# A change to a kernel

A Trainium2 kernel in raw Bass. Each change is traced through the code before it is run; then its result is given, and at the end why.

## The inputs

From the reference program:

~~~python
kernel_name = 'mk_vit_tower_cls_d2_tok_img768_r4_31c7b2'
~~~

The reference program's inputs, by name, type and shape:

~~~text
x: float32 [32, 3, 128, 128]
cls_tok: float32 [1, 1, 192]
L0_tok_a1_n1g: float32 [147]
L0_tok_a1_n1b: float32 [147]
L0_tok_a1_kqvw: float32 [147, 192]
L0_tok_a1_kqvb: float32 [192]
L0_tok_a1_projw: float32 [64, 64]
L0_tok_a1_projb: float32 [64]
L0_tok_a1_n2g: float32 [64]
L0_tok_a1_n2b: float32 [64]
L0_tok_a1_w1: float32 [64, 64]
L0_tok_a1_b1: float32 [64]
L0_tok_a1_w2: float32 [64, 64]
L0_tok_a1_b2: float32 [64]
L0_tok_a1_w: float32 [32, 64]
L0_tok_a2_n1g: float32 [576]
L0_tok_a2_n1b: float32 [576]
L0_tok_a2_kqvw: float32 [576, 192]
L0_tok_a2_kqvb: float32 [192]
L0_tok_a2_projw: float32 [64, 64]
L0_tok_a2_projb: float32 [64]
L0_tok_a2_n2g: float32 [64]
L0_tok_a2_n2b: float32 [64]
L0_tok_a2_w1: float32 [64, 64]
L0_tok_a2_b1: float32 [64]
L0_tok_a2_w2: float32 [64, 64]
L0_tok_a2_b2: float32 [64]
L0_tok_a2_w: float32 [32, 64]
L0_tok_proj_w: float32 [576, 192]
L0_tok_proj_b: float32 [192]
L0_attn_QW_w: float32 [192, 192]
L0_attn_QW_b: float32 [192]
L0_attn_KW_w: float32 [192, 192]
L0_attn_KW_b: float32 [192]
L0_attn_VW_w: float32 [192, 192]
L0_attn_VW_b: float32 [192]
L0_attn_OW_w: float32 [192, 192]
L0_attn_OW_b: float32 [192]
L0_ffn_ln1_g: float32 [192]
L0_ffn_ln1_b: float32 [192]
L0_ffn_qkv_w: float32 [576, 192]
L0_ffn_proj_w: float32 [192, 192]
L0_ffn_proj_b: float32 [192]
L0_ffn_ln2_g: float32 [192]
L0_ffn_ln2_b: float32 [192]
L0_ffn_gate_w: float32 [8, 192]
L0_ffn_gate_b: float32 [8]
L0_ffn_w1: float32 [8, 768, 192]
L0_ffn_b1: float32 [8, 768]
L0_ffn_w2: float32 [8, 192, 768]
L0_ffn_b2: float32 [8, 192]
L1_attn_A_w1: float32 [192, 384]
L1_attn_A_b1: float32 [384]
L1_attn_A_w2: float32 [384, 16]
L1_attn_A_b2: float32 [16]
L1_attn_B_w1: float32 [192, 384]
L1_attn_B_b1: float32 [384]
L1_attn_B_w2: float32 [384, 16]
L1_attn_B_b2: float32 [16]
L1_attn_C_w1: float32 [192, 384]
L1_attn_C_b1: float32 [384]
L1_attn_C_w2: float32 [384, 16]
L1_attn_C_b2: float32 [16]
L1_attn_d_w1: float32 [192, 192]
L1_attn_d_b1: float32 [192]
L1_attn_d_w2: float32 [192, 192]
L1_attn_d_b2: float32 [192]
L1_attn_D_param: float32 [192]
L1_attn_log_dt: float32 [192]
L1_ffn_Wg: float32 [8, 192]
L1_ffn_bg: float32 [8]
L1_ffn_W1: float32 [8, 469, 192]
L1_ffn_W2: float32 [8, 469, 192]
L1_ffn_W3: float32 [8, 192, 469]
~~~

## The kernel

This version passes the check below. Parts that the changes do not touch are left out, as marked.

~~~python
from contextlib import ExitStack
import concourse.bass as bass
from concourse import mybir
from concourse.alu_op_type import AluOpType as ALU
ACT = mybir.ActivationFunctionType
F32 = mybir.dt.float32
I32, U32 = mybir.dt.int32, mybir.dt.uint32
AX_X = mybir.AxisListType.X
PARTS = 128
BANK = 512
IMAGES, CHANNELS, SIDE = 32, 3, 128
EMB, FEATS = 64, 32
EPS = 1e-5
def dram(ap, offset, dims):
    return bass.AP(ap.tensor, offset, [list(d) for d in dims])
def spread(ap, axis, n):
    shape = list(ap.shape)
    return ap.unsqueeze(axis).broadcast_to(shape[:axis] + [n] + shape[axis:])
# ... lines 19 to 35 left out
class Later:
    KT = [(0, 128), (128, 128), (256, 128), (384, 128), (512, 65)]
    TAPS, DIM_IN = 9, 576
    def __init__(self, nc, ctx, src, w, pw, pb):
# ... lines 40 to 50 left out
        self.X = [st.sbuf(f"X{p}", [PARTS, 4, self.DIM_IN]) for p in range(2)]
# ... lines 52 to 61 left out
    def load_x(self, eng, i, parts):
        for n in parts:
            im, tl, ky = n // 6, n // 3 % 2, n % 3
            eng.dma_start(self.X[i % 2][:, 2 * im + tl, 192 * ky:192 * ky + 192],
# ... lines 66 to 119 left out
        nc, two, three = self.nc, 2 * BANK, 3 * BANK
# ... lines 121 to 143 left out
    def vector(self, dve, ps, hop):
        nc, two, three = self.nc, 2 * BANK, 3 * BANK
# ... lines 146 to 157 left out
            nc.vector.tensor_copy(self.WB[EMB:, FEATS:], ps[EMB:, two + 256:two + 256 + FEATS])
            dve.wait_ge(self.s_brow, 1)
            nc.vector.tensor_copy(self.W[EMB:EMB + 1, 4, 0:3 * EMB], self.brow[0:1, :]).then_inc(self.s_gain, 1)
        elif hop == 1:
            dve.wait_ge(self.s_turn, 1)
            nc.vector.tensor_copy(self.WT[:, 0:4, :].rearrange("p k c -> p (k c)"), ps[:, three:three + BANK])
            nc.vector.tensor_copy(self.WT[:, 4, 0:65], ps[:, two:two + 65]).then_inc(self.s_wt, 1)
        elif hop == 2:
            dve.wait_ge(self.s_feat, 1)
            nc.vector.tensor_copy(self.W[:, 0:4, 3 * EMB:], ps[:, three:three + 8 * FEATS].rearrange("p (k f) -> p k f", k=4))
            nc.vector.tensor_copy(self.W[0:65, 4, 3 * EMB:], ps[0:65, three + 8 * FEATS:three + 10 * FEATS]).then_inc(self.s_wt, 1)
        else:
            dve.wait_ge(self.s_feat, 2)
            nc.vector.tensor_tensor(self.W[:, 0:4, :], self.W[:, 0:4, :], spread(ps[:, two:two + 256], 1, 4), ALU.add)
            nc.vector.tensor_copy(self.W[:, 4, :], ps[:, two + 256:two + 512])
def patches(nc, name, image, rows_c, dst, w, later):
    quads, tiles, steps = 2, 8, IMAGES
    KERN, MAIN, REM, SLOT = 147, 126, 21, 32
    COLS = 256
    EARLY = 2
    IN_DMAS, OUT_DMAS = 4, 4
    IMG = (SIDE + 4) * CHANNELS * SIDE
    LINE = CHANNELS * SIDE
    half = tiles // 2 * PARTS
    with ExitStack() as ctx:
        st = Stage(nc, ctx, name)
        ps = st.psum()
        ident = later.ident
        W = st.sbuf("W", [PARTS, COLS])
        Wrem = st.sbuf("Wrem", [PARTS, COLS])
        projw1 = st.sbuf("projw1", [EMB + 1, EMB + 1])
        w1 = st.sbuf("w1", [PARTS, PARTS])
        w2 = st.sbuf("w2", [PARTS, PARTS])
        b1 = st.sbuf("b1", [PARTS, 1])
        b2 = st.sbuf("b2", [PARTS, EMB])
        mhalf = st.sbuf("mhalf", [PARTS, 8])
        epst = st.sbuf("eps", [PARTS, 8])
        X = [st.sbuf(f"X{p}", [PARTS, 21, 35]) for p in range(2)]
        H = st.sbuf("H", [PARTS, tiles, MAIN])
        R = st.sbuf("R", [PARTS, tiles, SLOT])
        stats = st.sbuf("stats", [PARTS, tiles, 6])
        mv = st.sbuf("mv", [PARTS, tiles, 2])
        rstd = st.sbuf("rstd", [PARTS, tiles])
        v1 = [st.sbuf(f"v1{p}", [PARTS, tiles, EMB + 1]) for p in range(2)]
        mask = st.sbuf("mask", [PARTS, 4])
        BDz = later.BDz
        names = ("x_in0", "x_in1", "out0", "out1", "copied0", "copied1", "border", "edge", "zero", "ones", "load", "gate",
                 "stat", "aggr", "eps1", "rstd1", "tail", "norm", "tr", "tm0", "tm1", "rem", "th0", "th1", "tails", "kq0", "kq1",
                 "sq0", "sq1", "v0", "v1", "xd0", "xd1", "z0", "z1", "exp", "kv", "kvp", "ke", "kvs", "same", "qt", "rq", "kp", "kps", "num", "den", "rden", "ymul", "y", "yb",
                 "stat2", "aggr2", "eps2", "rstd2", "norm2", "yt", "yts", "m1", "gelu", "m2", "fin")
        s = {n: st.sem(n) for n in names}
        def twice(each, i, p):
            return each * (i - p + 2) // 2 if isinstance(i, int) else (i - p) * (each // 2) + each
        def window(p, j):
            return X[p][:, :, 4 * j:4 * j + 7]
        def windows(p, r0, n):
            return bass.AP(X[p][:].tensor, 35 * r0, [list(X[p][:].ap[0]), [4, tiles], [35, n], [1, 7]])
        SPANS = ((2, 33), (0, 35), (0, 35), (0, 34))
        def statistics(dve, i, p):
            wait(dve, s["aggr"], tiles * i)
            dve.wait_ge(s["x_in%d" % p], twice(16 * IN_DMAS, i, p))
            for j in range(tiles):
                nc.vector.bn_stats(stats[:, j, :], window(p, j)).then_inc(s["stat"], 1)
        def aggregate(dve, i):
            dve.wait_ge(s["stat"], tiles * (i + 1))
            wait(dve, s["eps1"], i)
            dve.sem_inc(s["gate"], 1)
            for j in range(tiles):
                nc.vector.bn_aggr(mv[:, j, :], stats[:, j, :]).then_inc(s["aggr"], 1)
        def inverse_root(pool, i, aggr, eps, done, mvt, out):
            pool.wait_ge(s[aggr], tiles * (i + 1))
            nc.gpsimd.tensor_tensor(out[:], mvt[:, :, 1], epst[:], ALU.add).then_inc(s[eps], 1)
            pool.wait_ge(s[eps], i + 1)
            nc.gpsimd.tensor_tensor(out[:], out[:], mhalf[:], ALU.pow).then_inc(s[done], 1)
        def scale(pool, i, p):
            wait(pool, s["norm"], i)
            inverse_root(pool, i, "aggr", "eps1", "rstd1", mv, rstd)
            pool.wait_ge(s["rstd1"], i + 1)
            wait(pool, s["tr"], i)
            nc.gpsimd.tensor_tensor(R[:, :, 1:1 + REM].rearrange("p t (a b) -> p t a b", b=7), windows(p, 18, 3),
                                    spread(spread(rstd[:], 2, 3), 3, 7), ALU.mult).then_inc(s["tail"], 1)
            wait(pool, s["tm0"], i)
            wait(pool, s["tm1"], i)
            nc.gpsimd.tensor_tensor(H[:].rearrange("p t (a b) -> p t a b", b=7), windows(p, 0, 18),
                                    spread(spread(rstd[:], 2, 18), 3, 7), ALU.mult).then_inc(s["norm"], 1)
        def copy(eng, i, p):
            eng.dma_start(dram(rows_c, i * IMG + 2 * LINE, [(SIDE, CHANNELS), (LINE, SIDE), (1, SIDE)]),
                          dram(image, i * (CHANNELS * SIDE * SIDE), [(SIDE * SIDE, CHANNELS), (SIDE, SIDE), (1, SIDE)])).then_inc(s["copied%d" % p], 16)
        def load(eng, i, p):
            wait(eng, s["norm"], i - 1)
            eng.sem_inc(s["load"], 1)
            eng.wait_ge(s["copied%d" % p], twice(16, i, p))
            eng.sem_inc(s["load"], 1)
            for ob, (x0, n) in enumerate(SPANS):
                eng.dma_start(X[p][32 * ob:32 * ob + 32, :, x0:x0 + n],
                              dram(rows_c, i * IMG + 32 * ob - 2 + x0, [(4 * LINE, 32), (SIDE, 21), (1, n)])).then_inc(s["x_in%d" % p], 16)
        with ExitStack() as ctx2:
            s2 = Stage(nc, ctx2, name + "_prep")
            s_w, s_v, s_id, s_small, s_clear, s_mask, s_raw, s_gain, s_mean, s_wide, s_kq, s_kqs, s_feat, s_wb, s_b1, s_row, s_gb, s_pad = (
                s2.sem(n) for n in ("w", "v", "id", "small", "clear", "mask", "raw", "gain", "mean", "wide", "kq", "kqs", "feat", "wb", "b1", "row", "gb", "pad"))
            gb = s2.sbuf("gb", [2, KERN])
            gbp = s2.sbuf("gbp", [2, MAIN + PARTS])
            gbm = s2.sbuf("gbm", [PARTS, 2])
            gbr = s2.sbuf("gbr", [PARTS, 2])
            zeros = s2.sbuf("zeros", [IMAGES, 2 * LINE])
            Bm = s2.sbuf("Bm", [PARTS, PARTS])
            Br = s2.sbuf("Br", [SLOT, PARTS])
            Call = s2.sbuf("Call", [PARTS, PARTS])
            Crem = s2.sbuf("Crem", [PARTS, PARTS])
            C64 = s2.sbuf("C64", [PARTS, PARTS])
            sel = s2.sbuf("sel", [1, PARTS])
            kqvb = s2.sbuf("kqvb", [1, 3 * EMB])
            pbrow = s2.sbuf("pbrow", [1, EMB])
            pbcol = s2.sbuf("pbcol", [EMB, EMB + 1])
            wr2 = s2.sbuf("wr2", [FEATS, 2 * EMB])
            WB = s2.sbuf("WB", [PARTS, 2 * FEATS])
            WT = s2.sbuf("WT", [PARTS, 2, PARTS])
            g2 = s2.sbuf("g2", [PARTS, 1])
            n2b = s2.sbuf("n2b", [PARTS, 1])
            b1r = s2.sbuf("b1r", [PARTS, 1])
            block = ctx2.enter_context(nc.Block())
            NG, NW, NV = 2, 13, 10
            @block.sync
            def _(sp):
                ctx2.enter_context(nc.allow_non_contiguous_dma(reason="columns of a few hundred gains and biases"))
                sp.wait_ge(s_wide, 1)
                for n, frm in enumerate(("n1g", "n1b")):
                    sp.dma_start(gb[n:n + 1, :], dram(w[frm], 0, [(1, 1), (1, KERN)])).then_inc(s_gb, 16)
                for ky in range(7):
                    for r in range(4 if ky == 6 else 1):
                        to = Wrem[SLOT * r + 1:SLOT * r + 1 + REM] if ky == 6 else W[REM * ky:REM * ky + REM]
# ... lines 289 to 317 left out
            def _(pool):
# ... lines 319 to 328 left out
                nc.gpsimd.memset(R[:], 0.0).then_inc(s["ones"], 1)
# ... lines 330 to 332 left out
                nc.gpsimd.memset(R[:, :, 0:1], 1.0).then_inc(s["ones"], 1)
# ... lines 334 to 336 left out
                nc.gpsimd.affine_select(out=mask[:], in_=mask[:], compare_op=ALU.is_ge, fill=0.0, base=0,
                                        pattern=[[-SLOT, 4]], channel_multiplier=1).then_inc(s["ones"], 1)
                pool.wait_ge(s["ones"], 6)
                nc.gpsimd.affine_select(out=mask[:], in_=mask[:], compare_op=ALU.is_ge, fill=0.0, base=SLOT - 1,
                                        pattern=[[SLOT, 4]], channel_multiplier=-1).then_inc(s["ones"], 1)
# ... lines 342 to 344 left out
            def _(dve):
                nc.vector.memset(Wrem[:], 0.0)
# ... lines 347 to 349 left out
                nc.vector.memset(X[0][:], 0.0).then_inc(s["edge"], 1)
                nc.vector.memset(X[1][:], 0.0).then_inc(s["edge"], 1)
# ... lines 352 to 360 left out
                nc.vector.memset(Crem[:].rearrange("p (r c) -> p r c", c=SLOT)[:, :, 1:1 + REM], -1.0 / KERN)
                nc.vector.memset(sel[:].rearrange("p (r c) -> p r c", c=SLOT)[:, :, 0:1], 1.0).then_inc(s_wide, 1)
# ... lines 363 to 365 left out
                nc.vector.tensor_copy(gbp[:, MAIN:].rearrange("p (r s) -> p r s", s=SLOT)[:, :, 1:1 + REM].rearrange("p r (c x) -> p r c x", c=CHANNELS),
                                      spread(taken[:, 6], 1, 4)).then_inc(s_wide, 1)
# ... lines 368 to 371 left out
                nc.vector.tensor_copy(Bm[0:MAIN].rearrange("p (r c) -> p r c", c=SLOT)[:, :, 0], gbm[0:MAIN, 1:2].broadcast_to([MAIN, 4]))
                nc.vector.tensor_copy(Br[:].rearrange("p (r c) -> p r c", c=SLOT)[:, :, 0], gbr[0:SLOT, 1:2].broadcast_to([SLOT, 4])).then_inc(s_wide, 1)
                dve.wait_ge(s_raw, 1)
                nc.vector.tensor_scalar(W[0:MAIN, 0:3 * EMB], W[0:MAIN, 0:3 * EMB], gbm[0:MAIN, 0:1], None, ALU.mult).then_inc(s_gain, 1)
                nc.vector.tensor_scalar(Wrem[:, 0:3 * EMB], Wrem[:, 0:3 * EMB], gbr[:, 0:1], None, ALU.mult).then_inc(s_gain, 1)
# ... lines 377 to 383 left out
                nc.vector.tensor_tensor(Wrem[:, 0:3 * EMB], Wrem[:, 0:3 * EMB], ps[:, 0:3 * EMB], ALU.add).then_inc(s_gain, 1)
# ... lines 385 to 387 left out
                for n, place in enumerate((W[0:MAIN], Wrem[:])):
# ... lines 389 to 399 left out
            def _(pe):
# ... lines 401 to 407 left out
                rem, main = ps[:, 0:3 * EMB], ps[0:MAIN, BANK:BANK + 3 * EMB]
                nc.tensor.matmul(rem, Bm[0:MAIN, :], W[0:MAIN, 0:3 * EMB], start=True, stop=False)
                nc.tensor.matmul(rem, Br[:], Wrem[0:SLOT, 0:3 * EMB], start=False, stop=False)
                nc.tensor.matmul(rem, sel[:], kqvb[:], start=False, stop=False)
                nc.tensor.matmul(rem[:, 2 * EMB:3 * EMB], sel[:], pbrow[:], start=False, stop=False).then_inc(s_raw, 1)
                pe.wait_ge(s_gain, 2)
                nc.tensor.matmul(main, Call[0:MAIN, 0:MAIN], W[0:MAIN, 0:3 * EMB], start=True, stop=False)
                nc.tensor.matmul(main, Call[0:SLOT, 0:MAIN], Wrem[0:SLOT, 0:3 * EMB], start=False, stop=True).then_inc(s_mean, 1)
                nc.tensor.matmul(rem, Crem[0:MAIN, :], W[0:MAIN, 0:3 * EMB], start=False, stop=False)
                nc.tensor.matmul(rem, Crem[0:SLOT, :], Wrem[0:SLOT, 0:3 * EMB], start=False, stop=True).then_inc(s_mean, 1)
# ... lines 418 to 420 left out
                nc.tensor.transpose(ps[:, 4 * BANK:4 * BANK + PARTS], Wrem[:, 0:2 * EMB], ident[:]).then_inc(s_kq, 1)
# ... lines 422 to 433 left out
        RQ = st.sbuf("RQ", [PARTS, BANK])
# ... lines 435 to 440 left out
        one = st.sbuf("one", [PARTS, FEATS])
        same = st.sbuf("same", [PARTS, 4, FEATS])
# ... lines 443 to 454 left out
        def bank(b, n=BANK):
            return ps[:, b * BANK:b * BANK + n]
        KQ = [ps[:, (2 + 2 * q) * BANK:(4 + 2 * q) * BANK].rearrange("p (t c) -> p t c", c=COLS) for q in range(quads)]
# ... lines 458 to 462 left out
        def schedule(eng, body, lag, end=steps):
            first = lag + 2 + lag % 2
            for t in range(first):
                body(t, t % 2)
            with eng.Fori(first, end, 2) as t:
# ... lines 468 to 509 left out
        def _(pool):
            def body(t, p):
# ... lines 512 to 514 left out
                if live(l):
# ... lines 516 to 519 left out
                    nc.gpsimd.tensor_tensor(yb[:], y[:], spread(b2[:], 1, tiles), ALU.add).then_inc(s["yb"], 1)
# ... lines 521 to 524 left out
        def _(dve):
# ... lines 526 to 528 left out
            nc.vector.tensor_copy(same[:], spread(one[:], 1, 4)).then_inc(s["same"], 1)
            def exponent(i, q):
# ... lines 531 to 536 left out
                nc.vector.tensor_tensor(z[:, :, tl, :].rearrange("p a t f -> p t a f"), KQ[q][:, :, 3 * EMB:COLS].rearrange("p t (a f) -> p t a f", a=2),
                                        spread(xd[:, tl, :], 3, FEATS), ALU.subtract).then_inc(s["z%d" % q], 1)
            def keep_kp(i):
                dve.wait_ge(s["kp"], i + 1)
                wait(dve, s["num"], 2 * i)
                nc.vector.tensor_tensor(BD[:], spread(KP, 1, 4), spread(mask[:], 2, EMB + 1), ALU.mult).then_inc(s["kps"], 1)
            def attend(i, p):
# ... lines 544 to 551 left out
                for b in range(2):
                    nc.vector.tensor_tensor(y[:, 4 * b:4 * b + 4, :], NUM[b][:, :, 0:EMB], spread(rden[:, b, :], 2, EMB), ALU.mult).then_inc(s["ymul"], 1)
# ... lines 554 to 564 left out
            def normalise2(i):
                dve.wait_ge(s["rstd2"], i + 1)
                wait(dve, s["yt"], i)
                nc.vector.tensor_tensor(yn[:], y[:], spread(rstd2[:], 2, EMB), ALU.mult).then_inc(s["norm2"], 1)
# ... lines 569 to 596 left out
        def _(act):
            def squares(i, q):
# ... lines 599 to 601 left out
                nc.scalar.activation(sq[:, tl, :, :].rearrange("p t a e -> p t (a e)"), KQ[q][:, :, 0:2 * EMB], ACT.Square,
                                     scale=0.5 ** 0.5).then_inc(s["sq%d" % q], 1)
            def values(i, q, p):
                tl = slice(4 * q, 4 * q + 4)
                act.wait_ge(s["kq%d" % q], i + 1)
                wait(act, s["y"], i - 1)
                if isinstance(i, int) and i == 0:
                    act.wait_ge(s["ones"], 3)
                nc.scalar.copy(v1[p][:, tl, 0:EMB], KQ[q][:, :, 2 * EMB:3 * EMB]).then_inc(s["v%d" % q], 1)
            def body(t, p):
                m, k, l, n = t - 1, t - 2, t - 3, t - 4
                if live(n):
                    act.wait_ge(s["m1"], n + 1)
                    wait(act, s["m2"], n)
                    nc.scalar.activation(G[:].rearrange("p t c -> p (t c)"), bank(0, half), ACT.Gelu, bias=b1[:, 0:1]).then_inc(s["gelu"], 1)
                if live(m):
                    values(m, 0, 1 - p)
                    squares(m, 0)
                if live(k):
                    act.wait_ge(s["kv"], k + 1)
                    wait(act, s["ke"], k)
                    nc.scalar.copy(kvP[:], KV).then_inc(s["kvp"], 1)
                    act.wait_ge(s["qt"], k + 1)
                    wait(act, s["num"], 2 * k)
                    nc.scalar.copy(RQ[:, 256:256 + PARTS * quads], bank(7)[:, 256:256 + PARTS * quads]).then_inc(s["rq"], 1)
                if live(m):
                    squares(m, 1)
                    values(m, 1, 1 - p)
                if live(k):
                    act.wait_ge(s["ke"], k + 1)
                    wait(act, s["kp"], k)
                    nc.scalar.copy(kvT[:].rearrange("p r f -> p (r f)"), KE).then_inc(s["kvs"], 1)
                if live(l):
                    act.wait_ge(s["yt"], l + 1)
                    wait(act, s["m1"], l)
                    nc.scalar.copy(yT[:].rearrange("p t c -> p (t c)"), bank(7, half)).then_inc(s["yts"], 1)
                if live(t):
                    for q in range(quads):
                        act.wait_ge(s["tm%d" % q], t + 1)
                        wait(act, s["kq%d" % q], t)
                        nc.scalar.copy(hT[0:MAIN, q, :], ps[0:MAIN, q * BANK:(q + 1) * BANK]).then_inc(s["th%d" % q], 1)
                    act.wait_ge(s["tr"], t + 1)
                    nc.scalar.copy(RQ[:, 0:256], bank(3)[:, 0:256]).then_inc(s["rem"], 1)
                if live(m):
                    act.wait_ge(s["z0"], m + 1)
                    act.wait_ge(s["z1"], m + 1)
                    wait(act, s["kv"], m)
                    wait(act, s["qt"], m)
                    nc.scalar.activation(kpq[:].rearrange("p a t f -> p (a t f)"), z[:].rearrange("p a t f -> p (a t f)"), ACT.Exp).then_inc(s["exp"], 1)
            schedule(act, body, 4)
        @block.tensor
        def _(pe):
            def turn_tail(i):
                pe.wait_ge(s["tail"], i + 1)
                if isinstance(i, int) and i == 0:
                    pe.wait_ge(s["ones"], 4)
                wait(pe, s["z0"], i)
                for h in range(quads):
                    last = nc.tensor.transpose(bank(3)[:, PARTS * h:PARTS * h + PARTS],
                                               R[:, 4 * h:4 * h + 4, :].rearrange("p t c -> p (t c)"), ident[:])
                last.then_inc(s["tr"], 1)
            def turn_main(i, q):
                pe.wait_ge(s["norm"], i + 1)
                if q == 0:
                    wait(pe, s["gelu"], i - 3)
                else:
                    wait(pe, s["fin"], i - 3)
                for j in range(4):
                    last = nc.tensor.transpose(ps[0:MAIN, q * BANK + PARTS * j:q * BANK + PARTS * j + PARTS], H[:, 4 * q + j, :], ident[:])
                last.then_inc(s["tm%d" % q], 1)
            def add_tails(i, tiles_, first):
                for q, r in tiles_:
                    last = nc.tensor.matmul(KQ[q][:, r, :], RQ[SLOT * r:SLOT * r + SLOT, PARTS * q:PARTS * q + PARTS],
                                            Wrem[SLOT * r:SLOT * r + SLOT, :], start=first, stop=False, skip_group_check=True)
                return last
            def add_mains(i, tiles_):
                for q, j in tiles_:
                    last = nc.tensor.matmul(KQ[q][:, j, :], hT[0:MAIN, q, PARTS * j:PARTS * j + PARTS], W[0:MAIN, :], start=False, stop=True, skip_group_check=True)
                return last
            def first_half(i):
                pe.wait_ge(s["rem"], i + 1)
# ... lines 683 to 689 stand in the diff
                add_mains(i, ((0, 0), (0, 2), (1, 1), (1, 3)))
            def second_half(i):
                add_mains(i, ((0, 1), (0, 3))).then_inc(s["kq0"], 1)
            def last_mains(i):
                add_mains(i, ((1, 2), (1, 0))).then_inc(s["kq1"], 1)
            def keys_values(i, p):
                pe.wait_ge(s["exp"], i + 1)
                wait(pe, s["ymul"], 2 * i - 1)
                for j in range(tiles):
                    r = j % 4
                    last = nc.tensor.matmul(KV[SLOT * r:SLOT * r + SLOT, :], kpq[:, 0, j, :], v1[p][:, j, :], start=(j < 4), stop=(j >= 4))
                last.then_inc(s["kv"], 1)
            def sum_keys(i):
                pe.wait_ge(s["kvp"], i + 1)
                if isinstance(i, int) and i == 0:
                    pe.wait_ge(s["same"], 2)
                nc.tensor.matmul(KE, kvP[:], same[:].rearrange("p r f -> p (r f)"), start=True, stop=True).then_inc(s["ke"], 1)
            def turn_queries(i):
                pe.wait_ge(s["exp"], i + 1)
                wait(pe, s["ymul"], 2 * i)
                for q in range(quads):
                    last = nc.tensor.transpose(bank(7)[:, 256 + PARTS * q:256 + PARTS * q + PARTS],
                                               kpq[:, 1, 4 * q:4 * q + 4, :].rearrange("p t f -> p (t f)"), ident[:])
                last.then_inc(s["qt"], 1)
            def project_keys(i):
                pe.wait_ge(s["kvs"], i + 1)
                nc.tensor.matmul(KP, kvT[:].rearrange("p r f -> p (r f)"), projw1[:], start=True, stop=True).then_inc(s["kp"], 1)
            def numerators(i):
                pe.wait_ge(s["kps"], i + 1)
                pe.wait_ge(s["rq"], i + 1)
                wait(pe, s["yts"], i)
                for q in range(quads):
                    nc.tensor.matmul(NUM[q].rearrange("p t c -> p (t c)"), RQ[:, 256 + PARTS * q:256 + PARTS * q + PARTS], BD[:].rearrange("p r c -> p (r c)"),
                                     start=True, stop=True).then_inc(s["num"], 1)
            def turn_y(i):
                pe.wait_ge(s["norm2"], i + 1)
                pe.wait_ge(s["rq"], upto(i + 2))
                for j in range(tiles // 2):
                    last = nc.tensor.transpose(bank(7)[:, PARTS * j:PARTS * j + PARTS],
                                               yn[:, 2 * j:2 * j + 2, :].rearrange("p t e -> p (t e)"), ident[:])
                last.then_inc(s["yt"], 1)
            def mlp1(i):
                pe.wait_ge(s["yts"], i + 1)
                pe.wait_ge(s["th0"], upto(i + 4))
                if isinstance(i, int):
                    wait(pe, s["gelu"], i)
                nc.tensor.matmul(bank(0, half), w1[:], yT[:].rearrange("p t c -> p (t c)"), start=True, stop=True).then_inc(s["m1"], 1)
            def mlp2(i):
                pe.wait_ge(s["gelu"], i + 1)
                pe.wait_ge(s["th1"], upto(i + 4))
# ... lines 740 to 781 left out
def tokens(nc, later, dst, h0, cls, rows, known, ahead):
    tiles, steps, width = 4, IMAGES // 2, 577
# ... lines 784 to 789 left out
    with ExitStack() as ctx:
# ... lines 791 to 793 left out
        projb, mask, mhalf, epst, X = later.projb, later.mask, later.mhalf, later.epst, later.X
# ... lines 795 to 798 left out
        mv, rstd = pair("mv", [PARTS, tiles, 2]), pair("rstd", [PARTS, tiles])
# ... lines 800 to 817 left out
        names = ("ones", "border", "cls", "stat", "aggr", "eps1", "rstd1", "norm", "t0", "t1", "t2", "t3", "t4", "th0", "th1", "th2", "th3", "th4",
# ... lines 819 to 824 left out
        def bank(b, n=BANK):
            return ps[:, b * BANK:b * BANK + n]
        KQ = ps[:, 2 * BANK:4 * BANK].rearrange("p (t c) -> p t c", c=COLS)
# ... lines 828 to 885 left out
        def _(pool):
# ... lines 887 to 891 left out
            def root(i):
                mvt, out = mv[i % 2], rstd[i % 2]
                pool.wait_ge(s["aggr"], tiles * (i + 1))
                wait(pool, s["norm"], i - 1)
                nc.gpsimd.tensor_tensor(out[:], mvt[:, :, 1], epst[:], ALU.add).then_inc(s["eps1"], 1)
                pool.wait_ge(s["eps1"], i + 1)
                nc.gpsimd.tensor_tensor(out[:], out[:], mhalf[:], ALU.pow).then_inc(s["rstd1"], 1)
# ... lines 899 to 905 left out
            def bias_v(i):
                pool.wait_ge(s["v"], i + 1)
                wait(pool, s["y"], i)
                nc.gpsimd.tensor_tensor(vp[:], v1[:, :, 0:EMB], spread(projb[:], 1, tiles), ALU.add).then_inc(s["vp"], 1)
            def bias_y(i):
                pool.wait_ge(s["y"], i + 1)
                wait(pool, s["fin"], i)
                nc.gpsimd.tensor_tensor(yb[:], y[:], spread(b2[:], 1, tiles), ALU.add).then_inc(s["yb"], 1)
# ... lines 914 to 922 left out
        def _(dve):
            def statistics(i):
                wait(dve, s["aggr"], tiles * i)
                dve.wait_ge(later.s_x[i % 2], 16 * IN_DMAS * (i // 2 + 1))
                for j in range(tiles):
                    for h in range(2):
                        last = nc.vector.bn_stats(stats[:, j, h, :], X[i % 2][:, j, 288 * h:288 * h + 288])
                    last.then_inc(s["stat"], 1)
            def aggregate(i):
                dve.wait_ge(s["stat"], tiles * (i + 1))
                wait(dve, s["norm"], i - 1)
                wait(dve, s["eps1"], i - 1)
                dve.sem_inc(s["gate"], 1)
                for j in range(tiles):
                    nc.vector.bn_aggr(mv[i % 2][:, j, :], stats[:, j, :, :].rearrange("p a b -> p (a b)")).then_inc(s["aggr"], 1)
            def normalise(i):
                dve.wait_ge(s["rstd1"], i + 1)
                wait(dve, s["t2"], i - 1)
                for j in range(tiles):
                    nc.vector.tensor_scalar(hN[i % 2][:, j, :], X[i % 2][:, j, 0:main], mv[i % 2][:, j, 0:1], rstd[i % 2][:, j:j + 1],
                                            ALU.subtract, ALU.mult)
                for j in range(tiles):
                    last = nc.vector.tensor_scalar(hR[i % 2][:, 2 * (j % 2) + j // 2, 0:EMB - 1], X[i % 2][:, j, main:dim - 1], mv[i % 2][:, j, 0:1],
                                                   rstd[i % 2][:, j:j + 1], ALU.subtract, ALU.mult)
                last.then_inc(s["norm"], 1)
            def exponent(i):
# ... lines 949 to 953 left out
                nc.vector.tensor_tensor(z[:].rearrange("p a t f -> p t a f"), KQ[:, :, 3 * EMB:COLS].rearrange("p t (a f) -> p t a f", a=2),
                                        spread(xd[:], 3, FEATS), ALU.subtract).then_inc(s["z"], 1)
            def keep_kp(i):
                dve.wait_ge(s["kp"], i + 1)
                wait(dve, s["num"], i)
                nc.vector.tensor_tensor(BD[:], spread(KP, 1, 4), spread(mask[:], 2, EMB + 1), ALU.mult).then_inc(s["bd"], 1)
            def attend(i):
# ... lines 961 to 967 left out
                nc.vector.tensor_tensor(y[:], NUM[:, :, 0:EMB], spread(rden[:], 2, EMB), ALU.mult).then_inc(s["ymul"], 1)
# ... lines 969 to 1035 left out
        def _(act):
# ... lines 1037 to 1041 left out
            def squares(i):
                act.wait_ge(s["kq"], i + 1)
                wait(act, s["xd"], i)
                nc.scalar.activation(sq[:].rearrange("p t a e -> p t (a e)"), KQ[:, :, 0:2 * EMB], ACT.Square, scale=0.5 ** 0.5).then_inc(s["sq"], 1)
            def values(i):
# ... lines 1047 to 1051 left out
                nc.scalar.copy(v1[:, :, 0:EMB], KQ[:, :, 2 * EMB:3 * EMB]).then_inc(s["v"], 1)
# ... lines 1053 to 1057 left out
            def keep_kv(i):
                act.wait_ge(s["kv"], i + 1)
                wait(act, s["kp"], i)
                nc.scalar.copy(kvT[:].rearrange("p (i r) f -> p i r f", i=2), spread(KV.rearrange("p (i f) -> p i f", f=FEATS), 2, 2)).then_inc(s["kvs"], 1)
# ... lines 1062 to 1101 left out
        def _(pe):
            def turn(i, k):
                if k == 0:
                    wait(pe, s["th3"], upto(i))
                    if not 0 < i <= steps:
                        wait(pe, s["th0"], upto(i))
                elif k == 1:
                    wait(pe, s["th4"], upto(i))
                    if not 0 < i <= steps:
                        wait(pe, s["th1"], upto(i))
# ... lines 1112 to 1116 left out
                elif k == 3:
                    wait(pe, s["th0"], upto(i + 1))
                    if not 0 < i + 1 <= steps:
                        wait(pe, s["th3"], upto(i))
                elif k == 4:
                    wait(pe, s["th1"], upto(i + 1))
# ... lines 1123 to 1132 left out
            def matmuls(i, j):
                if j == 0:
# ... lines 1135 to 1137 left out
                    for h in range(2):
                        for u in range(2):
                            p0 = EMB * u
                            nc.tensor.matmul(KQ[:, h + 2 * u, :], hT[i % 2][p0:p0 + EMB, 4, PARTS * h:PARTS * h + PARTS], W[p0:p0 + EMB, 4, :],
                                             start=(h == 0), stop=False, skip_group_check=True)
                for k in range(4):
                    last = nc.tensor.matmul(KQ[:, j, :], hT[i % 2][:, k, PARTS * j:PARTS * j + PARTS], W[:, k, :], start=False, stop=(k == 3), skip_group_check=True)
# ... lines 1145 to 1302 left out
def attention(nc, name, raw, rows, known, stats, w, wts, second, fetch=None, ahead=None):
    HG = 6
    with ExitStack() as ctx:
# ... lines 1306 to 1315 left out
        with ExitStack() as ctx2:
# ... lines 1317 to 1328 left out
            COLS, NCH, WB, VAT = 416, 5, 4, 3 * PARTS
# ... lines 1330 to 1365 left out
            def _(pe):
# ... lines 1367 to 1415 left out
                for n in range(IMAGES // GROUP):
# ... lines 1417 to 1420 left out
                    for kb in (1, 0):
                        for i in range(GROUP):
# ... lines 1423 to 1426 left out
                            last = nc.tensor.matmul(ps[0:SEQ, bank * BANK + DIM * x:bank * BANK + DIM * x + DIM], xT[rows_, kb, at:at + SEQ],
                                                    W[rows_, kb, VAT:VAT + DIM], start=(kb == 1 and x == 0), stop=(kb == 0 and x == 1), skip_group_check=True)
# ... lines 1429 to 1431 left out
            def _(act):
# ... lines 1433 to 1442 left out
                tail = ps[:, (WB + 2) * BANK:(WB + 2) * BANK + PARTS].rearrange("p (k c) -> p k c", k=2)
                nc.scalar.copy(W[:, 0, 4 * PARTS:], tail[:, 0, :]).then_inc(s_ts, 1)
                for p0 in (0, EMB):
                    nc.scalar.copy(W[p0:p0 + EMB, 1, 4 * PARTS:], tail[0:EMB, 1, :]).then_inc(s_ts, 1)
# ... lines 1447 to 1462 left out
            def _(dve):
# ... lines 1464 to 1477 left out
                for n in range(IMAGES // 4):
                    dve.wait_ge(s_v, 2 * (n + 1))
                    for h in range(2):
                        bank = 2 * (n % 4) + h
                        nc.vector.tensor_tensor(v[:, 4 * n + h:4 * n + 4:2, :], ps[0:SEQ, bank * BANK:bank * BANK + 2 * DIM].rearrange("p (x c) -> p x c", x=2),
                                                spread(vb[:], 1, 2), ALU.add).then_inc(s_vs, 1)
        with ExitStack() as ctx2:
            s2 = Stage(nc, ctx2, name + "_images")
            ps = s2.psum()
            PAIRS, MAIN, SLOTS = IMAGES // 2, SEQ - 1, HEADS
# ... lines 1488 to 1514 left out
            def _(pool):
                for t in range(PAIRS + 3):
# ... lines 1517 to 1521 left out
                    if 0 <= n < PAIRS:
                        pool.wait_ge(s["rs"], n + 1)
                        wait(pool, s["pt"], 3 * (n - 1))
                        nc.gpsimd.tensor_tensor(P[n % 2][:], E[n % 2][:], spread(rs[n % 2][:], 2, SEQ), ALU.mult).then_inc(s["p"], 1)
            @block.vector
            def _(dve):
                last = qT[:].rearrange("p g (i s) -> p g i s", s=SEQ)[:, :, :, MAIN]
                nc.vector.tensor_tensor(lateq[:], spread(last, 3, HG), spread(spread(mask[:], 1, IMAGES), 1, 2), ALU.mult).then_inc(s["lq"], 1)
                for t in range(PAIRS + 5):
# ... lines 1531 to 1543 left out
                    if t < PAIRS:
# ... lines 1545 to 1548 left out
                        nc.vector.tensor_tensor(S[t % 2][:].rearrange("p (j x) k -> p j x k", j=3), bS,
                                                spread(mx[:].rearrange("p (j x) -> p j x", j=3), 3, SEQ), ALU.subtract).then_inc(s["sub"], 1)
                    if t == 1:
# ... lines 1552 to 1554 left out
                        nc.vector.tensor_tensor(lS[:], bR, spread(lmx[:], 2, SEQ), ALU.subtract).then_inc(s["lsub"], 1)
                    if t == 2:
# ... lines 1557 to 1561 left out
                        nc.vector.tensor_tensor(lE[:], lE[:], spread(lrs[:], 2, SEQ), ALU.mult).then_inc(s["lp"], 1)
# ... lines 1563 to 1663 left out
class NormedColumns:
# ... lines 1665 to 1668 left out
    def __init__(self, nc, st, ps, src, rows, xT, ident, xn, affine=None, raw=None, known=None, halves=True):
# ... lines 1670 to 1674 left out
        self.rstd1 = st.sbuf("norm_rstd1", [TILE, NTILE]) if raw is not None else None
        self.rstd = st.sbuf("norm_rstd", [TILE, NTILE])
        self.mhalf = st.sbuf("norm_mhalf", [TILE, NTILE])
        self.gb = st.sbuf("norm_gb", [HALF, 2, 2])
        self.loaded, self.gains, self.ident_done, self.consts, self.stat, self.moment, self.root, self.normed, self.in_psum, self.turned = (
            st.sem("norm_" + n) for n in ("loaded", "gains", "ident", "consts", "stat", "moment", "root", "normed", "in_psum", "turned"))
# ... lines 1681 to 1696 left out
    def roots(self, pool):
        pool.wait_ge(self.consts, 1)
        pool.wait_ge(self.moment, 7 if self.raw is None else 8)
        for n, out in ((2, self.rstd),) if self.raw is None else ((3, self.rstd), (2, self.rstd1)):
            for a, b in self.PIECES:
                self.nc.gpsimd.tensor_tensor(out[:, a:b], self.tmp[:, n, a:b], self.mhalf[:, a:b], ALU.pow).then_inc(self.root, 1)
    def normalise(self, dve, meanwhile=None):
# ... lines 1704 to 1708 left out
        if stats is None:
            stats = self.stats
            for i in range(NTILE):
                nc.vector.bn_stats(stats[:, i, :], frm[:, i, :]).then_inc(self.stat, 1)
            dve.wait_ge(self.stat, NTILE)
# ... lines 1714 to 1719 left out
        for n, (a, b) in enumerate(self.PIECES):
            dve.wait_ge(self.root, n + 1)
            for i in range(a, b):
                nc.vector.tensor_scalar(self.xn[:, i, :], frm[:, i, :], tmp[:, 0, i:i + 1], self.rstd[:, i:i + 1], ALU.subtract, ALU.mult).then_inc(self.normed, 1)
    def keep(self, dve, a, b):
        dve.wait_ge(self.root, 2 * len(self.PIECES))
        for i in range(a, b):
            self.nc.vector.tensor_scalar(self.rows[:, i, :], self.raw[:, i, :], self.tmp[:, 0, i:i + 1], self.rstd1[:, i:i + 1], ALU.subtract, ALU.mult)
# ... lines 1728 to 1766 left out
def state_space(nc, name, rows, known, stats, gains, bandc, w, fetch):
# ... lines 1768 to 1771 left out
    COLS = IMAGES * SPAN
    HCOLS = COLS // 2
# ... lines 1774 to 1781 left out
    with ExitStack() as ctx:
# ... lines 1783 to 1791 left out
        with ExitStack() as ctx2:
# ... lines 1793 to 1867 left out
            def _(dve):
# ... lines 1869 to 1878 left out
                nc.vector.tensor_tensor(EW[HALF:HALF + STATE, :, :].rearrange("p j (n r) -> p j n r", r=8),
                                        spread(dtr[HALF:HALF + STATE, :].rearrange("p (j r) -> p j r", r=8), 2, STATE),
                                        spread(spread(ident[HALF:HALF + STATE, HALF:HALF + STATE], 1, NCH), 3, 8), ALU.mult).then_inc(s_dtr, 1)
                dve.wait_ge(norm.in_psum, norm.COPIES)
                dve.wait_ge(s_c, 1)
                nc.vector.tensor_tensor(xn[:], xn[:], spread(Db[:], 1, NTILE), ALU.mult).then_inc(s_skip, 1)
# ... lines 1885 to 1931 left out
            def _(act):
# ... lines 1933 to 1938 left out
                def evacuate2(g):
# ... lines 1940 to 1942 left out
                    for i, (_, slot, _) in enumerate(slots):
# ... lines 1944 to 1947 left out
                        else:
                            nc.scalar.activation(ST[p].rearrange("p k (i c) -> p k i c", c=SPAN)[:, :, 4 * g:4 * g + 4, 1:SPAN], spread(got, 1, 2),
# ... lines 1950 to 1972 left out
        with ExitStack() as ctx2:
# ... lines 1974 to 1976 left out
            X = [s2.sbuf(f"X{p}", [PARTS, HCOLS]) for p in range(2)]
# ... lines 1978 to 2016 left out
            def _(dve):
                dve.wait_ge(s_rep, 32)
                def inputs(n):
# ... lines 2020 to 2022 left out
                    nc.vector.tensor_tensor(X[n % 2][:], grep[n % NEWEST][:], brep[:, cols], ALU.mult).then_inc(s_x, 1)
                inputs(0)
                for n in range(UNITS):
# ... lines 2026 to 2028 left out
                    nc.vector.tensor_tensor_scan(S[n % 2][:], X[n % 2][:], E[n % 2], 0.0, ALU.add, ALU.mult).then_inc(s_scan, 1)
# ... lines 2030 to 2088 left out
class RawExperts:
    def __init__(self, nc, ctx, name, w, gated, depth):
# ... lines 2091 to 2096 left out
        self.first = [st.sbuf(f"first{p}", [PARTS, self.parts, nft, DIM]) for p in range(depth)]
# ... lines 2098 to 2100 left out
    def load(self, eng, e):
        p, rest = e % self.depth, self.whole * PARTS
        for part in range(self.parts):
            frm = self.w["w1"][part]
            eng.dma_start(self.first[p][:, part, 0:self.whole, :],
                          dram(frm, e * (self.hidden * DIM), [(DIM, PARTS), (PARTS * DIM, self.whole), (1, DIM)])).then_inc(self.s_in[p], 16)
            if self.left:
                eng.dma_start(self.first[p][0:self.left, part, self.whole, :], dram(frm, e * (self.hidden * DIM) + rest * DIM, [(DIM, self.left), (1, DIM)])).then_inc(self.s_in[p], 16)
# ... lines 2109 to 2111 left out
def experts(nc, name, rows, base, h_out, known, stats, xs, ys, w, gated, early):
# ... lines 2113 to 2121 left out
    XW = 2 * DIM if gated else DIM
    with ExitStack() as ctx:
# ... lines 2124 to 2135 left out
        with ExitStack() as ctx2:
# ... lines 2137 to 2241 left out
            def _(pe):
                def body(e):
                    early.arrived(pe, e)
                    for n, (kind, a, kb, ts) in enumerate(jobs):
                        wait(pe, s_e, njobs * e + n - (nbanks - 1))
                        b = (3 + n % nbanks) * BANK
                        if kind == 1:
                            m0, m1 = PARTS * kb, DIM if kb else PARTS
                            for f, (c0, k) in enumerate(ts):
                                last = nc.tensor.transpose(ps[0:m1 - m0, b + PARTS * f:b + PARTS * f + k], early.first[e % depth][0:k, a, c0 // PARTS, m0:m1], ident[0:k, 0:k])
# ... lines 2252 to 2295 left out
            def _(dve):
# ... lines 2297 to 2323 left out
                for k in range(slots):
                    link(nc.vector.reduce_max(best[k][:], L[:], axis=AX_X))
                    link(nc.vector.tensor_tensor(key[:], L[:], spread(best[k][:], 2, EXPERTS), ALU.is_equal))
                    link(nc.vector.tensor_tensor(key[:], key[:], spread(order[:], 1, NTILE), ALU.mult))
                    link(nc.vector.reduce_max(top[:], key[:], axis=AX_X))
                    link(nc.vector.tensor_tensor(OH[k][:], key[:], spread(top[:], 2, EXPERTS), ALU.is_equal))
# ... lines 2330 to 2341 left out
                link(nc.vector.tensor_tensor(over[:], spread(incl[:, :, NTILE - 1], 2, NTH), spread(thr[:], 1, EXPERTS), ALU.is_gt))
# ... lines 2343 to 2347 left out
                link(nc.vector.tensor_tensor(place[:], spread(start[:], 1, NTILE), incl[:].rearrange("p e t -> p t e"), ALU.add))
                link(nc.vector.tensor_tensor(place[:], place[:], ps[0:TILE, BANK:BANK + NTILE * EXPERTS].rearrange("p (t e) -> p t e", e=EXPERTS), ALU.add))
                for k in range(slots):
# ... lines 2351 to 2357 left out
                    link(nc.vector.tensor_tensor(intile[k][:], spread(high[:], 2, ntiles), spread(tile[:], 1, NTILE), ALU.is_equal))
                    nc.vector.tensor_tensor(intile[k][:], intile[k][:], spread(token[k][:], 2, ntiles), ALU.mult)
                    nc.vector.tensor_tensor(inlane[k], spread(low[:], 2, PARTS), spread(lane[:], 1, NTILE), ALU.is_equal).then_inc(s_slot, 1)
                link(nc.vector.tensor_tensor(tge[:], spread(tn[:], 2, EXPERTS), spread(ntin[0:1, :], 1, ntiles), ALU.is_ge))
# ... lines 2362 to 2410 left out
        with ExitStack() as ctx2:
            s2 = Stage(nc, ctx2, name + "_tiles")
            ps = s2.psum()
            RING = 4
            X = [s2.sbuf(f"X{p}", [PARTS, XW]) for p in range(RING)]
# ... lines 2416 to 2452 left out
            def expert(eng, i):
                return eng.value_load(texp[0:1, i:i + 1] if isinstance(i, int) else texp[0:1, bass.ds(i, 1)], min_val=0, max_val=EXPERTS - 1)
            block = ctx2.enter_context(nc.Block())
            if not gated:
                @block.sync
                def _(sp):
# ... lines 2459 to 2462 left out
                    def body(t, n):
                        if live(t):
                            wait(sp, s_g1, 2 * (t - RING + 1))
                            e = expert(sp, t)
                            sp.dma_start(mine[n][:], W1[:, bass.ds(e, 1), :].rearrange("p a c -> p (a c)")).then_inc(s_mine[n], 16)
                    schedule(sp, body)
            else:
                @block.sync
                def _(sp):
                    def body(t, n):
                        if live(t):
                            wait(sp, s_l1, 2 * (t - RING + 1))
                            e = expert(sp, t)
                            sp.dma_start(mine[n][:], W1r[:, bass.ds(e, 1), :].rearrange("p a c -> p (a c)")).then_inc(s_mine[n], 16)
                    schedule(sp, body)
            @block.gpsimd
            def _(pool):
                def gather(t):
                    if t < ntiles:
                        wait(pool, s_y if gated else s_xt, t - RING + 1)
                        nc.gpsimd.indirect_dma_start(out=X[t % RING][:], out_offset=None, in_=dram(xs, 0, [(XW, TOKENS + 1), (1, XW)]),
                                                     in_offset=bass.IndirectOffsetOnAxis(ap=source[:, t:t + 1], axis=0)).then_inc(s_in[t % RING], 16)
                def scatter(t):
                    pool.wait_ge(s_y, t + 1)
                    wait(pool, s_out[(t - 1) % 2], 16 * ((t + 1) // 2))
                    if gated:
                        nc.gpsimd.indirect_dma_start(out=h_out, out_offset=bass.IndirectOffsetOnAxis(ap=target[:, t:t + 1], axis=0),
                                                     in_=Y[t % 2][:], in_offset=None, bounds_check=TOKENS - 1, oob_is_err=False).then_inc(s_out[t % 2], 16)
                    else:
                        nc.gpsimd.indirect_dma_start(out=dram(ys, 0, [(DIM, ROWS + TOKENS + 1), (1, DIM)]),
                                                     out_offset=bass.IndirectOffsetOnAxis(ap=target[:, t:t + 1], axis=0),
# ... lines 2494 to 2503 left out
            def _(pe):
                def turn(t, n):
                    pe.wait_ge(s_in[n], landed(t, n))
                    wait(pe, s_xts, t)
                    if gated:
                        wait(pe, s_xu, t)
                        nc.tensor.transpose(ps[:, 0:PARTS], X[n][:, 0:PARTS], ident[:])
                        last = nc.tensor.transpose(ps[0:EMB, 7 * BANK:7 * BANK + PARTS], X[n][:, PARTS:DIM], ident[:])
                    else:
                        nc.tensor.transpose(turned(0), X[n][:, 0:PARTS], ident[:])
                        last = nc.tensor.transpose(turned(1)[0:EMB], X[n][:, PARTS:DIM], ident[:])
                    last.then_inc(s_xt, 1)
                def second(k, p):
# ... lines 2517 to 2522 left out
                    for f, (c0, w_) in enumerate(fts):
                        last = nc.tensor.matmul(made(p), GT[p][0:w_, f, :], W2[0:w_, f, bass.ds(e, 1), :].rearrange("p a c -> p (a c)"),
                                                start=(f == 0), stop=(f == nft - 1))
                    last.then_inc(s_l2, 1)
                def body_direct(t, n):
# ... lines 2528 to 2531 left out
                    if live(m):
# ... lines 2533 to 2536 left out
                        for f in range(3):
                            for h in range(2):
                                p0 = EMB * h
                                nc.tensor.matmul(hidT(1 - p, 3 * h + f), mine[q][p0:p0 + EMB, hidden + PARTS * f:hidden + PARTS * f + PARTS],
                                                 XT[1 - p][p0:p0 + EMB, 1, :], start=(f == 0), stop=False, skip_group_check=True)
                        for f in range(nft):
                            last = nc.tensor.matmul(hidT(1 - p, f), mine[q][:, PARTS * f:PARTS * f + PARTS],
                                                    XT[1 - p][:, 0, :], start=False, stop=(f % 3 == 2), skip_group_check=True)
# ... lines 2545 to 2548 left out
                def body_turned(t, n):
# ... lines 2550 to 2559 left out
                    if live(t):
# ... lines 2561 to 2565 left out
                        for c in range(2):
                            nc.tensor.matmul(hid(c), XT[p][:, 0, :], W1[:, bass.ds(e, 1), cut * c:cut * c + cut].rearrange("p a c -> p (a c)"), start=True, stop=False)
# ... lines 2568 to 2611 left out
            def _(dve):
# ... lines 2613 to 2624 left out
                def finish(k, n):
# ... lines 2626 to 2631 left out
                    if gated:
                        nc.vector.tensor_tensor(Y[p][:], made(p), X[n][:, DIM:2 * DIM], ALU.add).then_inc(s_y, 1)
                    else:
                        nc.vector.tensor_tensor(Y[p][:], made(p), B2[:, bass.ds(e, 1), :].rearrange("p a c -> p (a c)"), ALU.add).then_inc(s_y, 1)
# ... lines 2636 to 2686 left out
def tower(nc, a, out):
# ... lines 2688 to 2701 left out
    first = {"w": {c: (a["L0_attn_" + c.upper() + "W_w"], 0) for c in "qkvo"}, "b": {c: a["L0_attn_" + c.upper() + "W_b"] for c in "qkvo"}}
# ... lines 2703 to 2708 left out
    with nc.sbuf_tensor("stats_a", [TILE, NTILE, 6], F32) as stats_a, nc.sbuf_tensor("stats_b", [TILE, NTILE, 6], F32) as stats_b, \
            nc.sbuf_tensor("h_b", [TILE, NTILE, DIM], F32) as h_b:
        with nc.sbuf_tensor("h_a", [TILE, NTILE, DIM], F32) as h_a, nc.cleanup_on_exit(), ExitStack() as ctx:
# ... lines 2712 to 2716 left out
            with nc.cleanup_on_exit(), ExitStack() as ctx2:
                atw = AttentionWeights(nc, ctx2, "atw", first, False)
# ... lines 2719 to 2724 left out
                with nc.cleanup_on_exit():
                    attention(nc, "at", None, h_a, stats_b, stats_a, first, atw, False, fetch, faw.load)
# ... lines 2727 to 2749 left out
~~~

## The check

Each version is built for the chip and then run in the instruction-level simulator with its race detector on. The run must end, and the outputs must be finite and agree with the reference within bounds. A version can fail by a data race, a semaphore race, a deadlock, NaN or inf, wrong values, a read of memory that it has not written, or a refusal by the build. The simulator fills memory that was never written with NaN and refuses most reads of bytes that still belong to an earlier tile.

## Change 1, to the kernel above

~~~diff
--- before.py
+++ after.py
@@ -683,7 +683,6 @@
                 wait(pe, s["z0"], i)
                 wait(pe, s["z1"], i)
                 add_tails(i, ((0, 0), (0, 2), (1, 1), (1, 3)), True).then_inc(s["tails"], 1)
-                pe.wait_ge(s["tails"], i + 1)
                 add_tails(i, ((0, 1), (0, 3), (1, 0), (1, 2)), False)
                 pe.wait_ge(s["th0"], i + 1)
                 pe.wait_ge(s["th1"], i + 1)
~~~

### Trace

1. The diff has one hunk, in `first_half` on the tensor queue. It deletes `pe.wait_ge(s["tails"], i + 1)` between two `add_tails` calls. The increment `.then_inc(s["tails"], 1)` stays. Touched: semaphore `tails`, `KQ[0]` and `KQ[1]` (PSUM banks 2 to 5), and operands `RQ` and `Wrem`. No shape or index changes.

2. Bank map. `KQ[q]` is `ps[:, (2 + 2 * q) * BANK:(4 + 2 * q) * BANK]` split into four groups of `COLS = 256` fp32, so two groups fill one 512-column bank. `KQ[0]`: r 0,1 in bank 2, r 2,3 in bank 3. `KQ[1]`: r 0,1 in bank 4, r 2,3 in bank 5. All outputs span 128 partitions, hence all four quadrants.

3. Row map. The operands are `RQ[SLOT * r:SLOT * r + SLOT, ...]` and `Wrem[SLOT * r:SLOT * r + SLOT, :]`, K = 32 at start partition 32r. The row tile is therefore r: 0, 32, 64 or 96.
   First call: (0,0) row 0 to bank 2; (0,2) row 64 to bank 3; (1,1) row 32 to bank 4; (1,3) row 96 to bank 5. Four rows, four banks.
   Second call: (0,1) row 32 to bank 2; (0,3) row 96 to bank 3; (1,0) row 0 to bank 4; (1,2) row 64 to bank 5. Again four rows, four banks.

4. Does either call collide within itself? No; the banks are distinct in each. Across the calls, each bank is written from two different row tiles: bank 2 from rows 0 and 32, bank 3 from 64 and 96, bank 4 from 32 and 0, bank 5 from 96 and 64.

5. What orders the two calls now? At i = 0 the last matmul of the first call raises `tails` to 1, and the next instruction was the wait for 1. At i = 15 the value was 16, and at i = 31 it was 32. With the line gone, only queue position is left between `add_tails(..., True)` and `add_tails(..., False)`. The other waits shown, `z0`, `z1` and `rem`, stand before the first call; `th0` and `th1` stand after the second.

6. Is queue position enough? The Trainium skill's PSUM page states that different row tiles may not access one PSUM bank at the same time, that software must synchronize them, and that two such writes into one bank and quadrant raise `PSUM_COLLISION` or give silently wrong sums. Its TensorE page has small row tiles run concurrently, starting about 4 ns apart.
   A counter-argument: that page also reports matmuls starting and ending in program order. (0,1) needs row tile 32, last used by (1,1), which was issued after (0,0), so bank 2 might be free by then. For bank 4, (1,0) needs row tile 0, last used by (0,0), while its bank was last written by (1,1). Only the stalls of (0,1) and (0,3) on their own row tiles would hold it back. That spacing is incidental timing, not a completion wait, so the suspicion stays open as an unordered pair in a bank.

7. Do the accumulate bits change? (0,0) with `start=True` clears bank 2 and (0,1) with `start=False` then overwrites its columns 256 to 511. Matmuls are issued in that order, and the column ranges are disjoint. Without a collision, the sums would be unchanged, so this closes as no separate fault.

8. Do the mains add a further conflict? `add_mains` uses `hT[0:MAIN, ...]` and `W[0:MAIN, :]`, K = 126, which covers all row groups. It is not one small row tile beside another, and its placement after the second call is unchanged.

9. Could `tails` hang or race? The printed code has no other wait on it. The increment remains, and an unused increment blocks no one. `kq0` and `kq1` are still raised by `second_half` and `last_mains`, so readers of `KQ` wait as before. A deadlock is closed by that.

10. Are other reads affected? `RQ[:, 0:256]` is still guarded by `pe.wait_ge(s["rem"], i + 1)`. The consumers' reads of the old `KQ` are guarded by `z0` and `z1` before the first call. For bank 3, `turn_tail` transposes are full-row writes whose result is copied before `rem` rises, so that pair stays ordered.

11. Weighing. The only fault found is four pairs of TensorE writes, one each in banks 2 to 5, from different row tiles with no completion wait between them. It appears on the first trip, i = 0, and recurs in every step. A checker that follows bank and row tile should report a PSUM bank conflict there before any output is compared. The remaining doubt is that in-order starts could keep the writes apart in simulated time. The forecast is a data race.

Verdict before the run: it fails with a data race (chance of passing: 12 in 100).

### Result

The version failed with a data race.

~~~text
PsumBankConflict: PSUM bank conflict (core 0): PE WRITE(a1_psum) and the earlier PE WRITE(a1_psum) both use PSUM bank 2, partitions 0-31, and nothing orders them: the earlier instruction is PE instruction #29 and engine PE is only synchronized with PE instructions through #28. PSUM collision: two Tensor Engine matmuls from different row tiles (stationary operands at SBUF partitions 0 and 32, tiling mode 32x128) write the same PSUM bank quadrant (partitions 0-127 and 0-127) without ordering. The PE array runs different row tiles of one tiling mode concurrently; on trn2 this is NRT error 1004 (PSUM_COLLISION) at 4 or more fp32 columns per matmul and silently wrong sums at 1-2 columns.
Prior Instruction I-1958 :  PE Matmult wait:S[a1_rem]>=1 out=[dt.float32@a1_psum_set+1024:[[4096, 128], [1, 256]]] in=[dt.float32@a1_Wrem_set:[[256, 32], [1, 256]], dt.float32@a1_RQ_set:[[512, 32], [1, 128]]] start_tensor_calc=True stop_tensor_calc=False tile_size=(32, 128) tile_position=(0, 0) 
Current Instruction I-1962 :  PE Matmult out=[dt.float32@a1_psum_set+1280:[[4096, 128], [1, 256]]] in=[dt.float32@a1_Wrem_set+8192:[[256, 32], [1, 256]], dt.float32@a1_RQ_set+16384:[[512, 32], [1, 128]]] start_tensor_calc=False stop_tensor_calc=False tile_size=(32, 128) tile_position=(32, 0) 
~~~

## Why change 1 failed

Another version passed the same check. Against the failing version (the hunks that bear on the fault; one other is left out):

~~~diff
--- before.py
+++ after.py
@@ -210,8 +210,8 @@
             return each * (i - p + 2) // 2 if isinstance(i, int) else (i - p) * (each // 2) + each
         def window(p, j):
             return X[p][:, :, 4 * j:4 * j + 7]
-        def windows(p, r0, n):
-            return bass.AP(X[p][:].tensor, 35 * r0, [list(X[p][:].ap[0]), [4, tiles], [35, n], [1, 7]])
+        def windows(p, r0, n, first=0, by=1):
+            return bass.AP(X[p][:].tensor, 35 * r0 + 4 * first, [list(X[p][:].ap[0]), [4 * by, tiles // by], [35, n], [1, 7]])
         SPANS = ((2, 33), (0, 35), (0, 35), (0, 34))
         def statistics(dve, i, p):
             wait(dve, s["aggr"], tiles * i)
@@ -234,8 +234,9 @@
             inverse_root(pool, i, "aggr", "eps1", "rstd1", mv, rstd)
             pool.wait_ge(s["rstd1"], i + 1)
             wait(pool, s["tr"], i)
-            nc.gpsimd.tensor_tensor(R[:, :, 1:1 + REM].rearrange("p t (a b) -> p t a b", b=7), windows(p, 18, 3),
-                                    spread(spread(rstd[:], 2, 3), 3, 7), ALU.mult).then_inc(s["tail"], 1)
+            for h in range(2):
+                nc.gpsimd.tensor_tensor(R[:, 4 * h:4 * h + 4, 1:1 + REM].rearrange("p t (a b) -> p t a b", b=7), windows(p, 18, 3, h, 2),
+                                        spread(spread(rstd[:, h:tiles:2], 2, 3), 3, 7), ALU.mult).then_inc(s["tail"], 1)
             wait(pool, s["tm0"], i)
             wait(pool, s["tm1"], i)
             nc.gpsimd.tensor_tensor(H[:].rearrange("p t (a b) -> p t a b", b=7), windows(p, 0, 18),
@@ -652,7 +653,7 @@
         @block.tensor
         def _(pe):
             def turn_tail(i):
-                pe.wait_ge(s["tail"], i + 1)
+                pe.wait_ge(s["tail"], 2 * (i + 1))
                 if isinstance(i, int) and i == 0:
                     pe.wait_ge(s["ones"], 4)
                 wait(pe, s["z0"], i)
@@ -669,10 +670,11 @@
                 for j in range(4):
                     last = nc.tensor.transpose(ps[0:MAIN, q * BANK + PARTS * j:q * BANK + PARTS * j + PARTS], H[:, 4 * q + j, :], ident[:])
                 last.then_inc(s["tm%d" % q], 1)
-            def add_tails(i, tiles_, first):
-                for q, r in tiles_:
-                    last = nc.tensor.matmul(KQ[q][:, r, :], RQ[SLOT * r:SLOT * r + SLOT, PARTS * q:PARTS * q + PARTS],
-                                            Wrem[SLOT * r:SLOT * r + SLOT, :], start=first, stop=False, skip_group_check=True)
+            def add_tails(i):
+                for h in range(2):
+                    for r in range(4):
+                        last = nc.tensor.matmul(KQ[r // 2][:, 2 * (r % 2) + h, :], RQ[SLOT * r:SLOT * r + SLOT, PARTS * h:PARTS * h + PARTS],
+                                                Wrem[SLOT * r:SLOT * r + SLOT, :], start=(h == 0), stop=False, skip_group_check=True)
                 return last
             def add_mains(i, tiles_):
                 for q, j in tiles_:
@@ -682,8 +684,7 @@
                 pe.wait_ge(s["rem"], i + 1)
                 wait(pe, s["z0"], i)
                 wait(pe, s["z1"], i)
-                add_tails(i, ((0, 0), (0, 2), (1, 1), (1, 3)), True).then_inc(s["tails"], 1)
-                add_tails(i, ((0, 1), (0, 3), (1, 0), (1, 2)), False)
+                add_tails(i)
                 pe.wait_ge(s["th0"], i + 1)
                 pe.wait_ge(s["th1"], i + 1)
                 add_mains(i, ((0, 0), (0, 2), (1, 1), (1, 3)))
~~~

`add_tails` takes its stationary rows from `RQ[SLOT * r:SLOT * r + SLOT, ...]`, so r selects the row tile, while each PSUM bank holds two neighbouring r of one q. Job (0, 0) writes columns 0 to 255 of bank 2 from row tile 0 (element offset 1024). Job (0, 1) writes columns 256 to 511 of that bank from row tile 32 (offset 1280). These are I-1958 and I-1962, four matmuls apart. The deleted `pe.wait_ge(s["tails"], i + 1)` stood between the calls and held the second until the first call's last matmul had completed. Without it, the message finds PE synchronized only through #28, and the earlier writer is #29.

The deciding rule is in the PSUM skill page and the message: different row tiles must not access one bank and quadrant concurrently, and software must order them. Disjoint columns do not help.

The repaired `add_tails` sends row r to `KQ[r // 2][:, 2 * (r % 2) + h, :]`, which is bank 2 + r. Each bank then has one row tile, so no wait is needed. `windows` and `scale` place image tile 2r + h in the matching slot, and `turn_tail` now waits for both halves. This is a cure, not a silencing. A chip would be harmed as well: at 256 columns the page and message give error 1004 when the writes overlap. Not run on a chip.

The trace in hindsight. Steps 3 and 4 decided it: the row tile and bank map gives rows 0 and 32 in bank 2, and step 6 applied the row-tile rule to it. Step 5 correctly identified queue position as the only order left. The timing counter-argument in step 6 (row tile 32 last used by (1,1), stalls holding (1,0) back) rested on a guess about overlap, and the result settles it for the checker: issue order does not count. Step 9's statement that nothing else printed waits on `tails` agrees with the repair, which drops the increment of `tails`. The four pairs were all predicted; the message names only the one in bank 2, and the other three are likely.

To carry over. When a wait between K = 32 matmuls is removed, tabulate row tile against PSUM bank for every matmul on both sides of it; a bank quadrant reached from two row tiles of one tiling mode needs a completion wait or an explicit drain between them, or a layout that gives each bank quadrant one row tile.
